# TensorE synchronisation in the attention slots: PSUM ring claims for the final unit, and the ordering of the shared transpose and output bank between units

A Trainium2 kernel in raw Bass, reviewed for correctness before it was run.

## The reference

~~~python
import numpy as np
import jax
import jax.numpy as jnp
def _softmax(x, axis=-1):
    return jax.nn.softmax(x, axis=axis)
def _gelu(x):
    return jax.nn.gelu(x, approximate=True)
def _silu(x):
    return jax.nn.silu(x)
def _sigmoid(x):
    return jax.nn.sigmoid(x)
def _layernorm(x, axis=-1, eps=1e-05):
    m = jnp.mean(x, axis=axis, keepdims=True)
    v = jnp.var(x, axis=axis, keepdims=True)
    return (x - m) / jnp.sqrt(v + eps)
def _scatter_add(tgt, idx, src, axis=0):
    return tgt.at[idx].add(src)
def _segment_sum(src, seg, n):
    return jax.ops.segment_sum(src, seg, n)
kernel_name = 'mk_pixart_seq_d1_seqx_r4_915f68'
def setup_inputs(seed: int=0):
    np.random.seed(seed)
    _w = jnp.asarray
    def _rec_inputs():
        import jax
        import jax.numpy as jnp
        _rk = jax.random.key(seed)
        x = -0.0005207 + 1.001 * jax.random.normal(jax.random.fold_in(_rk, 1), (4, 512, 256), jnp.float32)
        _lenS = 512 - jax.random.randint(jax.random.fold_in(_rk, 7), (4,), 0, max(1, 512 // 4) + 1, jnp.int32)
        _lenS2 = 512 - jax.random.randint(jax.random.fold_in(_rk, 8), (4,), 0, max(1, 512 // 4) + 1, jnp.int32)
        cond_1024 = 0.000887014 + 1.03683 * jax.random.normal(jax.random.fold_in(_rk, 11), (4, 256), jnp.float32)
        _ctx_768P = jax.random.normal(jax.random.fold_in(_rk, 12), (4, 16, 192), jnp.float32)
        _ctx_768c = jax.random.dirichlet(jax.random.fold_in(_rk, 512), 0.3 * jnp.ones((16,), jnp.float32), (4, 512))
        _ctx_768t = jnp.einsum('bsk,bkd->bsd', _ctx_768c, _ctx_768P)
        _ctx_768t = _ctx_768t * jax.lax.rsqrt(jnp.mean(jnp.square(_ctx_768t)) + 1e-12) * 0.953939
        ctx_768 = 0.000599585 + 1.00006 * (_ctx_768t + 0.3 * jax.random.normal(jax.random.fold_in(_rk, 612), (4, 512, 192), jnp.float32))
        return (x, cond_1024, ctx_768)
    x, cond_1024, ctx_768 = _rec_inputs()
    def _L0_xcond_setup():
        import jax, jax.numpy as jnp
        import numpy as np
        B, N, M = (2, 256, 128)
        D, H, DH = (256, 16, 64)
        MID = H * DH
        DC = 192
        MULT = 4
        EPS = 1e-05
        def _ln(x, w, b):
            mu = jnp.mean(x, -1, keepdims=True)
            var = jnp.mean((x - mu) ** 2, -1, keepdims=True)
            return (x - mu) * jax.lax.rsqrt(var + EPS) * w + b
        def _sincos(n, d):
            inv = 1.0 / 10000.0 ** (jnp.arange(0, d, 2, dtype=jnp.float32) / d)
            ang = jnp.arange(n, dtype=jnp.float32)[:, None] * inv[None, :]
            return (jnp.sin(ang), jnp.cos(ang))
        def _rope(x, sin, cos):
            s = sin[None, None]
            c = cos[None, None]
            xe = x[..., ::2]
            xo = x[..., 1::2]
            re = xe * c - xo * s
            ro = xe * s + xo * c
            return jnp.stack((re, ro), axis=-1).reshape(x.shape)
        def _heads(t):
            b, n, _ = t.shape
            return t.reshape(b, n, H, DH).transpose(0, 2, 1, 3)
        def _attn(xq, ctx, wq, wkv, wo, bo):
            q = _heads(xq @ wq)
            k, v = jnp.split(ctx @ wkv, 2, axis=-1)
            k = _heads(k)
            v = _heads(v)
            sq, cq = _sincos(q.shape[2], DH)
            sk, ck = _sincos(k.shape[2], DH)
            q = _rope(q, sq, cq)
            k = _rope(k, sk, ck)
            sim = jnp.einsum('bhnd,bhmd->bhnm', q, k) * DH ** (-0.5)
            a = jax.nn.softmax(sim, axis=-1)
            o = jnp.einsum('bhnm,bhmd->bhnd', a, v)
            o = o.transpose(0, 2, 1, 3).reshape(xq.shape[0], xq.shape[1], MID)
            return o @ wo + bo
        def _adaln(x, c, lw, lb, gw, gb, bw, bb):
            g = (c @ gw + gb)[:, None, :]
            bt = (c @ bw + bb)[:, None, :]
            return _ln(x, lw, lb) * (1.0 + g) + bt
        ks = jax.random.split(jax.random.key(seed), 24)
        s = 0.02
        inp = {'x': jax.random.normal(ks[0], (B, N, D), jnp.float32), 'cond': jax.random.normal(ks[1], (B, D), jnp.float32), 'context': jax.random.normal(ks[2], (B, M, DC), jnp.float32), 'ln1_w': jnp.ones((D,), jnp.float32), 'ln1_b': jnp.zeros((D,), jnp.float32), 'g1_w': jax.random.normal(ks[3], (D, D), jnp.float32) * s, 'g1_b': jnp.zeros((D,), jnp.float32), 'b1_w': jax.random.normal(ks[4], (D, D), jnp.float32) * s, 'b1_b': jnp.zeros((D,), jnp.float32), 'ln2_w': jnp.ones((D,), jnp.float32), 'ln2_b': jnp.zeros((D,), jnp.float32), 'g2_w': jax.random.normal(ks[5], (D, D), jnp.float32) * s, 'g2_b': jnp.zeros((D,), jnp.float32), 'b2_w': jax.random.normal(ks[6], (D, D), jnp.float32) * s, 'b2_b': jnp.zeros((D,), jnp.float32), 'sa_wq': jax.random.normal(ks[7], (D, MID), jnp.float32) * s, 'sa_wkv': jax.random.normal(ks[8], (D, 2 * MID), jnp.float32) * s, 'sa_wo': jax.random.normal(ks[9], (MID, D), jnp.float32) * s, 'sa_bo': jnp.zeros((D,), jnp.float32), 'ca_lnc_w': jnp.ones((DC,), jnp.float32), 'ca_lnc_b': jnp.zeros((DC,), jnp.float32), 'ca_wq': jax.random.normal(ks[10], (D, MID), jnp.float32) * s, 'ca_wkv': jax.random.normal(ks[11], (DC, 2 * MID), jnp.float32) * s, 'ca_wo': jax.random.normal(ks[12], (MID, D), jnp.float32) * s, 'ca_bo': jnp.zeros((D,), jnp.float32), 'ff_w1': jax.random.normal(ks[13], (D, MULT * D), jnp.float32) * s, 'ff_b1': jnp.zeros((MULT * D,), jnp.float32), 'ff_w2': jax.random.normal(ks[14], (MULT * D, D), jnp.float32) * s, 'ff_b2': jnp.zeros((D,), jnp.float32)}
        return inp
    _L0_xcond_all = _L0_xcond_setup()
    _L0_xcond_in = {k: v for k, v in _L0_xcond_all.items() if k in ('ln1_w', 'ln1_b', 'g1_w', 'g1_b', 'b1_w', 'b1_b', 'ln2_w', 'ln2_b', 'g2_w', 'g2_b', 'b2_w', 'b2_b', 'sa_wq', 'sa_wkv', 'sa_wo', 'sa_bo', 'ca_lnc_w', 'ca_lnc_b', 'ca_wq', 'ca_wkv', 'ca_wo', 'ca_bo', 'ff_w1', 'ff_b1', 'ff_w2', 'ff_b2')}
    del _L0_xcond_all
    return {'x': x, 'cond_1024': cond_1024, 'ctx_768': ctx_768, 'L0_xcond_ln1_w': _L0_xcond_in['ln1_w'], 'L0_xcond_ln1_b': _L0_xcond_in['ln1_b'], 'L0_xcond_g1_w': _L0_xcond_in['g1_w'], 'L0_xcond_g1_b': _L0_xcond_in['g1_b'], 'L0_xcond_b1_w': _L0_xcond_in['b1_w'], 'L0_xcond_b1_b': _L0_xcond_in['b1_b'], 'L0_xcond_ln2_w': _L0_xcond_in['ln2_w'], 'L0_xcond_ln2_b': _L0_xcond_in['ln2_b'], 'L0_xcond_g2_w': _L0_xcond_in['g2_w'], 'L0_xcond_g2_b': _L0_xcond_in['g2_b'], 'L0_xcond_b2_w': _L0_xcond_in['b2_w'], 'L0_xcond_b2_b': _L0_xcond_in['b2_b'], 'L0_xcond_sa_wq': _L0_xcond_in['sa_wq'], 'L0_xcond_sa_wkv': _L0_xcond_in['sa_wkv'], 'L0_xcond_sa_wo': _L0_xcond_in['sa_wo'], 'L0_xcond_sa_bo': _L0_xcond_in['sa_bo'], 'L0_xcond_ca_lnc_w': _L0_xcond_in['ca_lnc_w'], 'L0_xcond_ca_lnc_b': _L0_xcond_in['ca_lnc_b'], 'L0_xcond_ca_wq': _L0_xcond_in['ca_wq'], 'L0_xcond_ca_wkv': _L0_xcond_in['ca_wkv'], 'L0_xcond_ca_wo': _L0_xcond_in['ca_wo'], 'L0_xcond_ca_bo': _L0_xcond_in['ca_bo'], 'L0_xcond_ff_w1': _L0_xcond_in['ff_w1'], 'L0_xcond_ff_b1': _L0_xcond_in['ff_b1'], 'L0_xcond_ff_w2': _L0_xcond_in['ff_w2'], 'L0_xcond_ff_b2': _L0_xcond_in['ff_b2']}
def reference(x, cond_1024, ctx_768, L0_xcond_ln1_w, L0_xcond_ln1_b, L0_xcond_g1_w, L0_xcond_g1_b, L0_xcond_b1_w, L0_xcond_b1_b, L0_xcond_ln2_w, L0_xcond_ln2_b, L0_xcond_g2_w, L0_xcond_g2_b, L0_xcond_b2_w, L0_xcond_b2_b, L0_xcond_sa_wq, L0_xcond_sa_wkv, L0_xcond_sa_wo, L0_xcond_sa_bo, L0_xcond_ca_lnc_w, L0_xcond_ca_lnc_b, L0_xcond_ca_wq, L0_xcond_ca_wkv, L0_xcond_ca_wo, L0_xcond_ca_bo, L0_xcond_ff_w1, L0_xcond_ff_b1, L0_xcond_ff_w2, L0_xcond_ff_b2):
    import jax
    import jax.numpy as jnp
    def _L0_xcond_ref(x, cond, context, ln1_w, ln1_b, g1_w, g1_b, b1_w, b1_b, ln2_w, ln2_b, g2_w, g2_b, b2_w, b2_b, sa_wq, sa_wkv, sa_wo, sa_bo, ca_lnc_w, ca_lnc_b, ca_wq, ca_wkv, ca_wo, ca_bo, ff_w1, ff_b1, ff_w2, ff_b2):
        import jax, jax.numpy as jnp
        import numpy as np
        B, N, M = (2, 256, 128)
        D, H, DH = (256, 16, 64)
        MID = H * DH
        DC = 192
        MULT = 4
        EPS = 1e-05
        def _ln(x, w, b):
            mu = jnp.mean(x, -1, keepdims=True)
            var = jnp.mean((x - mu) ** 2, -1, keepdims=True)
            return (x - mu) * jax.lax.rsqrt(var + EPS) * w + b
        def _sincos(n, d):
            inv = 1.0 / 10000.0 ** (jnp.arange(0, d, 2, dtype=jnp.float32) / d)
            ang = jnp.arange(n, dtype=jnp.float32)[:, None] * inv[None, :]
            return (jnp.sin(ang), jnp.cos(ang))
        def _rope(x, sin, cos):
            s = sin[None, None]
            c = cos[None, None]
            xe = x[..., ::2]
            xo = x[..., 1::2]
            re = xe * c - xo * s
            ro = xe * s + xo * c
            return jnp.stack((re, ro), axis=-1).reshape(x.shape)
        def _heads(t):
            b, n, _ = t.shape
            return t.reshape(b, n, H, DH).transpose(0, 2, 1, 3)
        def _attn(xq, ctx, wq, wkv, wo, bo):
            q = _heads(xq @ wq)
            k, v = jnp.split(ctx @ wkv, 2, axis=-1)
            k = _heads(k)
            v = _heads(v)
            sq, cq = _sincos(q.shape[2], DH)
            sk, ck = _sincos(k.shape[2], DH)
            q = _rope(q, sq, cq)
            k = _rope(k, sk, ck)
            sim = jnp.einsum('bhnd,bhmd->bhnm', q, k) * DH ** (-0.5)
            a = jax.nn.softmax(sim, axis=-1)
            o = jnp.einsum('bhnm,bhmd->bhnd', a, v)
            o = o.transpose(0, 2, 1, 3).reshape(xq.shape[0], xq.shape[1], MID)
            return o @ wo + bo
        def _adaln(x, c, lw, lb, gw, gb, bw, bb):
            g = (c @ gw + gb)[:, None, :]
            bt = (c @ bw + bb)[:, None, :]
            return _ln(x, lw, lb) * (1.0 + g) + bt
        attn_in = _adaln(x, cond, ln1_w, ln1_b, g1_w, g1_b, b1_w, b1_b)
        x = _attn(attn_in, attn_in, sa_wq, sa_wkv, sa_wo, sa_bo) + x
        cross_in = _adaln(x, cond, ln1_w, ln1_b, g1_w, g1_b, b1_w, b1_b)
        ctx_n = _ln(context, ca_lnc_w, ca_lnc_b)
        x = _attn(cross_in, ctx_n, ca_wq, ca_wkv, ca_wo, ca_bo) + x
        ffn_in = _adaln(x, cond, ln2_w, ln2_b, g2_w, g2_b, b2_w, b2_b)
        h = jax.nn.gelu(ffn_in @ ff_w1 + ff_b1, approximate=False)
        x = h @ ff_w2 + ff_b2 + x
        return x
    x = _L0_xcond_ref(x, cond_1024, ctx_768, L0_xcond_ln1_w, L0_xcond_ln1_b, L0_xcond_g1_w, L0_xcond_g1_b, L0_xcond_b1_w, L0_xcond_b1_b, L0_xcond_ln2_w, L0_xcond_ln2_b, L0_xcond_g2_w, L0_xcond_g2_b, L0_xcond_b2_w, L0_xcond_b2_b, L0_xcond_sa_wq, L0_xcond_sa_wkv, L0_xcond_sa_wo, L0_xcond_sa_bo, L0_xcond_ca_lnc_w, L0_xcond_ca_lnc_b, L0_xcond_ca_wq, L0_xcond_ca_wkv, L0_xcond_ca_wo, L0_xcond_ca_bo, L0_xcond_ff_w1, L0_xcond_ff_b1, L0_xcond_ff_w2, L0_xcond_ff_b2)
    return x
_drawn_inputs = setup_inputs
def setup_inputs(seed=0):
    import zlib
    import numpy as np
    out = dict(_drawn_inputs(seed))
    spreads = {'L0_xcond_ln1_w': (1.0, 0.6),
     'L0_xcond_ln1_b': (0.0, 0.384),
     'L0_xcond_g1_b': (0.0, 0.8),
     'L0_xcond_b1_b': (0.0, 0.358),
     'L0_xcond_ln2_w': (1.0, 0.6),
     'L0_xcond_ln2_b': (0.0, 0.618),
     'L0_xcond_g2_b': (0.0, 0.693),
     'L0_xcond_b2_b': (0.0, 0.764),
     'L0_xcond_sa_bo': (0.0, 0.1),
     'L0_xcond_ca_lnc_w': (1.0, 0.6),
     'L0_xcond_ca_lnc_b': (0.0, 0.531),
     'L0_xcond_ca_bo': (0.0, 0.1),
     'L0_xcond_ff_b1': (0.0, 0.271),
     'L0_xcond_ff_b2': (0.0, 0.1)}
    factors = {'L0_xcond_g1_w': 7.83, 'L0_xcond_sa_wq': 8.0, 'L0_xcond_ca_wq': 8.0}
    for name, (base, spread) in spreads.items():
        noise = np.random.default_rng([zlib.crc32(name.encode()), seed]).standard_normal(out[name].shape)
        drawn = base * np.exp(spread * noise) if base else spread * noise
        out[name] = jnp.asarray(drawn.astype(out[name].dtype))
    for name, factor in factors.items():
        out[name] = (out[name] * factor).astype(out[name].dtype)
    return out
~~~

## The kernel before

This version failed with a data race:

~~~text
PsumBankConflict: PSUM bank conflict (core 0): PE WRITE(ps) and the earlier DVE READ(ps) both use PSUM bank 6, partitions 0-31, and nothing orders them: the earlier instruction is DVE instruction #188 and engine PE is only synchronized with DVE instructions through #186. Two engines may not access one 2048-byte PSUM bank within the same 32-partition quadrant at the same time, reads included and whether or not their bytes overlap (here partitions 0-127 on DVE and 0-127 on PE): the bank is one single-ported RAM per partition and the hardware does not arbitrate. On trn2 the NEFF runs to completion and NRT reports TRAINIUM_NC_ERROR_TYPE_PSUM_COLLISION (NRT_EXEC_COMPLETED_WITH_ERR, code 1004), a colliding read can return corrupted data and a colliding Activation or DVE write is mostly dropped; measured for every pairing of a PE write, an Activation read or write and a DVE read or write in one block, clean across quadrants and across banks. Order the two with a semaphore wait, or put them on different banks. (neuron-cc's scheduler fences such pairs, in a pass concourse does not run; Tile serializes the accesses to each PSUM bank.)
Prior Instruction I-5405 : DVE TensorTensor wait:S[o_projected]>=R[DVE_tmp_5332] out=[dt.float32@x_set+512:[[4096, 128], [1, 512]]] in=[dt.float32@ps_set+3072:[[4096, 128], [1, 512]], dt.float32@x_set+512:[[4096, 128], [1, 512]]] op=AluOpType.add  update:S[o_added]++1
[cut]
~~~

~~~python
import concourse.bass as bass
from concourse import mybir
from contextlib import ExitStack
F32 = mybir.dt.float32
F32R = mybir.dt.float32r
I32 = mybir.dt.int32
ALU = mybir.AluOpType
ACT = mybir.ActivationFunctionType
AX = mybir.AxisListType
NB = 4
N = 512
TT = N // 128
D = 256
KT = D // 128
DC = 192
CK = DC // KT
DH = 64
H = 16
NP = H // 2
FF = 4 * D
FT = FF // 128
EPS = 1e-5
NEWTON = 3
RSQRT_GUESS = float(0x5F3759DF)
QKV = 3 * 128
WQKV = KT * QKV
WPACK = WQKV + D
T_BLOCKS = 2 * TT
S_TILES = 2 * TT
X_ROUNDS = 4
AHEAD = 5
RING = (("T", 0), ("S", 5), ("T", 1), ("S", 6), ("T", 2), ("S", 7), ("T", 3), ("S", 8),
        ("S", 9), ("T", 4), ("T", 5), ("S", 10), ("T", 6), ("S", 11), ("T", 7), ("S", 12))
CROSS = NP
def build(nc, x_d, ctx_d, pack_d, cond_d, ada_d, cols_d, ctxln_d, rows_d, w1_d, w2_d, rope_d, out_d):
    stack = ExitStack()
    with stack:
        attention_only = ExitStack()
        def sb(name, shape, dt=F32, where=stack):
            return where.enter_context(nc.sbuf_tensor(name, shape, dt))
        def sem(name):
            return stack.enter_context(nc.semaphore(name))
        x = sb("x", [128, NB, TT, D])
        xn_hi = sb("xn_hi", [128, NB, KT, N], F32R)
        xn_lo = sb("xn_lo", [128, NB, KT, N], F32R)
        ident = sb("ident", [128, 128])
        zero = sb("zero", [128, 1])
        cols = sb("cols", [128, 8 * KT + FT])
        cond = sb("cond", [128, KT, NB])
        ada_scale = sb("ada_scale", [128, 2, KT, NB])
        ada_shift = sb("ada_shift", [128, 2, KT, NB])
        ada_g1 = sb("ada_g1", [128, 2, KT, NB])
        ada_gb = sb("ada_gb", [128, 2, KT, NB])
        bias_rows = sb("bias_rows", [128, 3, D])
        stats = sb("stats", [128, TT, 6])
        mean_var = sb("mean_var", [128, TT, 2])
        rstd = sb("rstd", [128, TT])
        var_eps = sb("var_eps", [128, TT])
        newton = sb("newton", [128, TT])
        z = sb("z", [128, TT, D])
        y = sb("y", [128, N])
        def asb(name, shape, dt=F32):
            return sb(name, shape, dt, attention_only)
        ctx_hi = asb("ctx_hi", [128, NB, KT, N], F32R)
        ctx_lo = asb("ctx_lo", [128, NB, KT, N], F32R)
        ctx_in = asb("ctx_rows", [128, NB - 1, TT, DC])
        ctx_ln = asb("ctx_ln", [CK, 2, KT])
        ada_w = asb("ada_w", [128, 4, KT, D])
        rope = asb("rope", [128, 2, TT, 4, DH])
        w_raw = asb("w_raw", [128, WPACK])
        w_hi = asb("w_hi", [128, WQKV], F32R)
        w_lo = asb("w_lo", [128, WQKV], F32R)
        wo_hi = asb("wo_hi", [128, D], F32R)
        wo_lo = asb("wo_lo", [128, D], F32R)
        rot_a = asb("rot_a", [128, 2, 4, DH])
        rot_b = asb("rot_b", [128, 2, 4, DH])
        rotated = asb("rotated", [128, TT, 4, 2, DH])
        q_hi = asb("q_hi", [128, 2, 2, N], F32R)
        q_lo = asb("q_lo", [128, 2, 2, N], F32R)
        k_parts = asb("k_parts", [128, 2, 2, N], F32R)
        v = asb("v", [128, NB, TT, 128])
        probs = asb("probs", [128, S_TILES, N])
        probs_t = asb("probs_t", [128, T_BLOCKS, N])
        neg_max = asb("neg_max", [128, 2, S_TILES])
        row_sum = asb("row_sum", [128, 2, S_TILES])
        row_inv = asb("row_inv", [128, 2, S_TILES])
        o_hi = asb("o_hi", [128, N], F32R)
        o_lo = asb("o_lo", [128, N], F32R)
        attention_only.close()
        w1_hi = sb("w1_hi", [128, KT, FF], F32R)
        w1_lo = sb("w1_lo", [128, KT, FF], F32R)
        w2_hi = sb("w2_hi", [128, FT, D], F32R)
        w2_lo = sb("w2_lo", [128, FT, D], F32R)
        w1_raw = sb("w1_raw", [128, KT, FF])
        w2_raw = sb("w2_raw", [128, FT, D])
        hid = sb("hid", [128, 4, N])
        hid_hi = sb("hid_hi", [128, 4, N], F32R)
        hid_lo = sb("hid_lo", [128, 4, N], F32R)
        ps = stack.enter_context(nc.psum_tensor("ps", [128, 8, N], F32))
        def ring_ps(kind, n):
            return ps[:, RING.index((kind, n if kind == "T" or n >= AHEAD else n + S_TILES)) % 4, :]
        av_ps = ps[:, 4, :]
        proj_ps = (ps[:, 5, :], ps[:, 7, :])
        side_ps = ps[:, 6, :]
        out_ps = (av_ps, side_ps)
        ada_in = sem("ada_in")
        cols_in = sem("cols_in")
        rope_in = sem("rope_in")
        rows_in = sem("rows_in")
        x_in = [sem(f"x_in{b}") for b in range(NB)]
        ctx_loaded = sem("ctx_loaded")
        ident_ready = sem("ident_ready")
        zero_ready = sem("zero_ready")
        ada_mm = sem("ada_mm")
        ada_step = sem("ada_step")
        ln_step = sem("ln_step")
        ln_turned = sem("ln_turned")
        ln_scaled = sem("ln_scaled")
        ln_rounded = sem("ln_rounded")
        ln_split = sem("ln_split")
        biased = sem("biased")
        w_loaded = sem("w_loaded")
        w_step = sem("w_step")
        w_split = sem("w_split")
        wo_step = sem("wo_step")
        wo_split = sem("wo_split")
        projected = sem("projected")
        roped = sem("roped")
        v_ready = sem("v_ready")
        rot_ready = sem("rot_ready")
        qk_turned = sem("qk_turned")
        qk_high = sem("qk_high")
        qk_low = sem("qk_low")
        scored = sem("scored")
        maxed = sem("maxed")
        exped = sem("exped")
        inverted = sem("inverted")
        normed = sem("normed")
        turned = sem("turned")
        probs_t_ready = sem("probs_t_ready")
        averaged = sem("averaged")
        o_high = sem("o_high")
        o_low = sem("o_low")
        o_projected = sem("o_projected")
        o_added = sem("o_added")
        ffw_loaded = sem("ffw_loaded")
        ffw_high = sem("ffw_high")
        ffw_split = sem("ffw_split")
        hid_mm = sem("hid_mm")
        hid_ready = sem("hid_ready")
        hid_rounded = sem("hid_rounded")
        hid_split = sem("hid_split")
        y_step = sem("y_step")
        y_added = sem("y_added")
        stored = sem("stored")
        X, C = 0, 1
        order = [(X, b, 0) for b in range(NB)]
        after_self = {0: [(C, 0)], 1: [(C, 1), (X, 0)], 2: [(C, 2), (X, 1)], 3: [(C, 3), (X, 2)], 4: [(X, 3)]}
        after_cross = {1: [(X, 0)], 2: [(X, 1)], 3: [(X, 2)], 4: [(X, 3)]}
        for slots, ada in ((after_self, 0), (after_cross, 1)):
            for s in sorted(slots):
                order += [(kind, b, ada) for kind, b in slots[s]]
        place = {}
        for n, (kind, b, ada) in enumerate(order):
            place[(kind, b, len([1 for o in order[:n] if o[0] == kind and o[1] == b]))] = n
        def norms(phase, s):
            which = (after_self, after_cross)[phase].get(s, [])
            return [place[(kind, b, (phase + 1) if kind == X else 0)] for kind, b in which]
        def x_norms_before(n):
            return sum(1 for kind, _, _ in order[:n] if kind == X)
        UNITS = 4 * 2 * NP
        X_READ = 3 * TT + 2 + 3 * NEWTON
        def run_slots(eng, slot, norm):
            done = NB
            for phase in range(2):
                first = phase * NP
                with eng.Fori(first, first + NP - 1) as w:
                    for b in range(NB):
                        slot(w * 4 + b, b, w, phase, (phase, phase), [], done)
                w = first + NP - 1
                for b in range(NB):
                    ahead = tuple(phase if b + k < NB else (1 if phase == 0 else None) for k in (1, 2))
                    lns = norms(phase, b)
                    slot(4 * w + b, b, w, phase, ahead, lns, done)
                    done += len(lns)
                for n in norms(phase, NB):
                    norm(n)
                    done += 1
        def if_any(which, step):
            return step if which is not None else lambda *args: None
        def source(n):
            kind, b, _ = order[n]
            return (x[:, b, :, :], 128) if kind == X else (ctx_in[:, b % (NB - 1), :, :], CK)
        ADA_STEPS = 4 * 2 * KT
        block = stack.enter_context(nc.Block())
        @block.sync
        def _(sp):
            sp.dma_start(x[:, 0, :, :], x_d[0].rearrange("(t p) d -> p t d", p=128)).then_inc(x_in[0], 16)
            sp.dma_start(w_raw[:, :], pack_d[0]).then_inc(w_loaded, 16)
            for b in range(1, NB):
                sp.dma_start(x[:, b, :, :], x_d[b].rearrange("(t p) d -> p t d", p=128)).then_inc(x_in[b], 16)
            for b in range(NB - 1):
                sp.dma_start(ctx_in[:, b, :, :], ctx_d[b].rearrange("(t p) d -> p t d", p=128))\
                  .then_inc(ctx_loaded, 16)
            for first, end in ((1, NP + 1), (NP + 1, 2 * NP)):
                with sp.Fori(first, end) as w:
                    sp.wait_ge(w_split, w)
                    sp.wait_ge(wo_split, w)
                    sp.dma_start(w_raw[:, :], pack_d[bass.ds(w, 1), :, :].rearrange("a p c -> p (a c)"))\
                      .then_inc(w_loaded, 16)
                if first == 1:
                    sp.wait_ge(ln_split, 2 * place[(C, 0, 0)] + 2)
                    sp.dma_start(ctx_in[:, 0, :, :], ctx_d[NB - 1].rearrange("(t p) d -> p t d", p=128))\
                      .then_inc(ctx_loaded, 16)
            sp.wait_ge(ln_split, 2 * place[(C, NB - 1, 0)] + 2)
            sp.dma_start(w1_raw[:, :, :], w1_d).then_inc(ffw_loaded, 16)
            sp.dma_start(w2_raw[:, :, :], w2_d).then_inc(ffw_loaded, 16)
            with sp.Fori(0, NB) as b:
                sp.wait_ge(y_added, b + 1)
                sp.dma_start(out_d[bass.ds(b, 1), :, :].rearrange("a (t p) d -> p (a t) d", p=128),
                             x[:, bass.ds(b, 1), :, :].rearrange("p a t d -> p (a t) d")).then_inc(stored, 16)
            sp.wait_ge(stored, 16 * NB)
        @block.gpsimd
        def _(pool):
            pool.memset(ident[:, :], 0.0).then_inc(ident_ready, 1)
            pool.memset(zero[:, :], 0.0).then_inc(zero_ready, 1)
            pool.wait_ge(ident_ready, 1)
            pool.affine_select(out=ident[:, :], in_=ident[:, :], compare_op=ALU.not_equal, fill=1.0,
                               base=0, pattern=[[-1, 128]], channel_multiplier=1).then_inc(ident_ready, 1)
            def split_wo(w):
                raw = w_raw[:, WQKV:WPACK]
                pool.tensor_tensor(wo_hi[:, :], raw, zero[:, :].broadcast_to([128, D]), ALU.add).then_inc(wo_step, 1)
                pool.wait_ge(wo_step, w + 1)
                pool.tensor_tensor(wo_lo[:, :], raw, wo_hi[:, :], ALU.subtract)\
                    .then_inc(wo_split, 1)
            def add_rotation(u, tt):
                pool.wait_ge(roped, 4 * u + tt + 1)
                a = rot_a[:, tt % 2, :, :].unsqueeze(2).broadcast_to([128, 4, 2, DH])
                c = rot_b[:, tt % 2, :, :].unsqueeze(2).broadcast_to([128, 4, 2, DH])
                pool.tensor_tensor(rotated[:, tt, :, :, :], a, c, ALU.add).then_inc(rot_ready, 1)
            def add_bias(n):
                kind, b, _ = order[n]
                if kind == X:
                    k = sum(1 for kind, _, _ in order[:n] if kind == X) // NB
                    pool.wait_ge(ln_step, X_READ * (n + 1))
                    pool.tensor_tensor(x[:, b, :, :], x[:, b, :, :],
                                       bias_rows[:, k, :].unsqueeze(1).broadcast_to([128, TT, D]),
                                       ALU.add).then_inc(biased, 1)
            pool.wait_ge(zero_ready, 1)
            for tt in range(TT):
                add_rotation(0, tt)
            pool.wait_ge(rows_in, 16)
            for n in range(NB):
                add_bias(n)
            pool.wait_ge(qk_turned, X_ROUNDS)
            for tt in range(TT):
                add_rotation(1, tt)
            def slot(u, b, w, phase, ahead, lns, done):
                for tt in range(TT):
                    if ahead[1] is not None:
                        if tt == 0:
                            pool.wait_ge(qk_turned, 4 * u + 8)
                        add_rotation(u + 2, tt)
                    if tt == 0 and b == 0:
                        pool.wait_ge(w_loaded, 16 * w + 16)
                        split_wo(w)
                for n in lns:
                    add_bias(n)
            run_slots(pool, slot, add_bias)
        @block.scalar
        def _(act):
            act.dma_start(cond[:, :, :], cond_d).then_inc(ada_in, 16)
            act.dma_start(ada_w[:, :, :, :], ada_d).then_inc(ada_in, 16)
            act.dma_start(cols[:, :], cols_d).then_inc(cols_in, 16)
            act.dma_start(ctx_ln[:, :, :], ctxln_d).then_inc(cols_in, 16)
            act.dma_start(rope[:, :, :, :, :], rope_d).then_inc(rope_in, 16)
            act.dma_start(bias_rows[:, :, :], rows_d.partition_broadcast(128)).then_inc(rows_in, 16)
            def norm(n):
                kind, b, ada = order[n]
                rows = source(n)[1]
                for r in range(KT):
                    act.wait_ge(ln_turned, 2 * n + r + 1)
                    if 2 * n + r > 0:
                        act.wait_ge(ln_split, 2 * n + r)
                    if kind == X:
                        scale, shift = ada_scale[:, ada, r, b:b + 1], ada_shift[:, ada, r, b:b + 1]
                    else:
                        scale, shift = ctx_ln[:, 0, r:r + 1], ctx_ln[:, 1, r:r + 1]
                    act.activation(y[0:rows, :], side_ps[0:rows, :], ACT.Identity, bias=shift, scale=scale)\
                       .then_inc(ln_scaled, 1)
            def keep_v(u, b, tt):
                act.wait_ge(projected, 4 * u + tt + 1)
                act.copy(v[:, b, tt, :], proj_ps[tt % 2][:, 2 * 128:QKV]).then_inc(v_ready, 1)
            def high(u, par, r):
                act.wait_ge(qk_turned, 4 * u + r + 1)
                dst = (k_parts if r % 2 else q_hi)[:, par, r // 2, :]
                act.copy(dst, side_ps).then_inc(qk_high, 1)
            def exp(u, par, i):
                act.wait_ge(maxed, 8 * u + i + 1)
                act.activation(probs[:, i, :], ring_ps("S", i), ACT.Exp, bias=neg_max[:, par, i:i + 1],
                               accum_out=row_sum[:, par, i:i + 1]).then_inc(exped, 1)
            def keep_turned(u, j):
                act.wait_ge(turned, 8 * u + j + 1)
                act.copy(probs_t[:, j, :], ring_ps("T", j)).then_inc(probs_t_ready, 1)
            def round_w(w):
                act.wait_ge(w_loaded, 16 * w + 16)
                act.copy(w_hi[:, :], w_raw[:, 0:WQKV]).then_inc(w_step, 1)
            round_w(0)
            act.wait_ge(cols_in, 32)
            act.wait_ge(ada_step, ADA_STEPS)
            norm(0)
            for tt in range(TT):
                keep_v(0, 0, tt)
            for r in range(X_ROUNDS):
                high(0, 0, r)
            for n in range(1, NB):
                norm(n)
            for tt in range(TT):
                keep_v(1, 1, tt)
            for i in range(AHEAD):
                exp(0, 0, i)
            def slot(u, b, w, phase, ahead, lns, done):
                par = b % 2
                v2 = if_any(ahead[1], lambda tt: keep_v(u + 2, (b + 2) % NB, tt))
                hi1 = if_any(ahead[0], lambda r: high(u + 1, 1 - par, r))
                e1 = if_any(ahead[0], lambda i: exp(u + 1, 1 - par, i))
                keep_turned(u, 0)
                exp(u, par, 5)
                keep_turned(u, 1)
                exp(u, par, 6)
                hi1(0)
                keep_turned(u, 2)
                exp(u, par, 7)
                v2(0)
                hi1(1)
                keep_turned(u, 3)
                v2(1)
                e1(0)
                hi1(2)
                e1(1)
                keep_turned(u, 4)
                keep_turned(u, 5)
                hi1(3)
                e1(2)
                keep_turned(u, 6)
                v2(2)
                e1(3)
                keep_turned(u, 7)
                e1(4)
                act.wait_ge(averaged, 4 * u + 4)
                act.copy(o_hi[:, :], av_ps).then_inc(o_high, 1)
                v2(3)
                if b == 1 and not (isinstance(w, int) and w == 2 * NP - 1):
                    round_w(w + 1)
                for n in lns:
                    norm(n)
            run_slots(act, slot, norm)
            act.wait_ge(projected, 4 * UNITS)
            act.wait_ge(ffw_loaded, 32)
            act.copy(w1_hi[:, :, :], w1_raw[:, :, :]).then_inc(ffw_high, 1)
            act.copy(w2_hi[:, :, :], w2_raw[:, :, :]).then_inc(ffw_high, 1)
            with act.Fori(0, NB) as b:
                for f in range(FT):
                    act.wait_ge(hid_mm, 8 * b + f + 1)
                    if f >= 4:
                        act.wait_ge(hid_split, 8 * b + f - 3)
                    act.activation(hid[:, f % 4, :], ps[:, f % 4, :], ACT.Gelu,
                                   bias=cols[:, 8 * KT + f:8 * KT + f + 1]).then_inc(hid_ready, 1)
        @block.tensor
        def _(pe):
            pe.wait_ge(ada_in, 32)
            for m in range(4):
                for kt in range(KT):
                    for kc in range(KT):
                        mm = pe.matmul(proj_ps[1][:, (m * KT + kt) * NB:(m * KT + kt + 1) * NB],
                                       ada_w[:, m, kc, kt * 128:(kt + 1) * 128], cond[:, kc, :],
                                       start=(kc == 0), stop=(kc == KT - 1))
            mm.then_inc(ada_mm, 1)
            pe.wait_ge(ident_ready, 2)
            def parts(out, a_hi, a_lo, b_hi, b_lo, first=True, last=True):
                pe.matmul(out, a_hi, b_hi, start=first, stop=False)
                pe.matmul(out, a_hi, b_lo, start=False, stop=False)
                return pe.matmul(out, a_lo, b_hi, start=False, stop=last)
            def norm(n):
                rows = source(n)[1]
                pe.wait_ge(ln_step, X_READ * (n + 1))
                for r in range(KT):
                    if 2 * n + r > 0:
                        pe.wait_ge(ln_scaled, 2 * n + r)
                    for tt in range(TT):
                        mm = pe.transpose(side_ps[0:rows, tt * 128:(tt + 1) * 128],
                                          z[:, tt, r * rows:(r + 1) * rows], ident[:, :])
                    mm.then_inc(ln_turned, 1)
            def project(u, b, w, phase, tt, first=False):
                cut = slice(tt * 128, (tt + 1) * 128)
                if tt == 0:
                    pe.wait_ge(ln_split, 2 * place[(X, b, phase)] + 2)
                    pe.wait_ge(w_split, w + 1)
                if not (first and tt < 2):
                    pe.wait_ge(roped, 4 * u + tt - 1)
                out = proj_ps[tt % 2]
                if phase == 0:
                    for kt in range(KT):
                        c = slice(kt * QKV, (kt + 1) * QKV)
                        mm = parts(out[:, 0:QKV], xn_hi[:, b, kt, cut], xn_lo[:, b, kt, cut],
                                   w_hi[:, c], w_lo[:, c], kt == 0, kt == KT - 1)
                else:
                    if tt == 0:
                        pe.wait_ge(ln_split, 2 * place[(C, b, 0)] + 2)
                    for kt in range(KT):
                        c = slice(kt * 128, (kt + 1) * 128)
                        parts(out[:, 0:128], xn_hi[:, b, kt, cut], xn_lo[:, b, kt, cut],
                              w_hi[:, c], w_lo[:, c], kt == 0, kt == KT - 1)
                    for kt in range(KT):
                        c = slice(KT * 128 + kt * 256, KT * 128 + (kt + 1) * 256)
                        mm = parts(out[:, 128:QKV], ctx_hi[0:CK, b, kt, cut], ctx_lo[0:CK, b, kt, cut],
                                   w_hi[0:CK, c], w_lo[0:CK, c], kt == 0, kt == KT - 1)
                mm.then_inc(projected, 1)
            def turn_qk(u, r, done, first=False):
                if r == 0:
                    pe.wait_ge(rot_ready, 4 * u + 4)
                    pe.wait_ge(ln_scaled, 2 * done)
                if not (first and r == 0):
                    pe.wait_ge(qk_low, 4 * u + r)
                for tt in range(TT):
                    mm = pe.transpose(side_ps[:, tt * 128:(tt + 1) * 128],
                                      rotated[:, tt, 2 * (r % 2) + r // 2, :, :].rearrange("p a d -> p (a d)"), ident[:, :])
                mm.then_inc(qk_turned, 1)
            def claim(kind, n, u):
                pos = RING.index((kind, n))
                before, m = RING[pos - 4]
                count = 8 * u + m + (1 if pos >= 4 else -7)
                if not (pos < 4 and before == "T") and not (isinstance(u, int) and count <= 0):
                    pe.wait_ge(exped if before == "S" else probs_t_ready, count)
                return ps[:, pos % 4, :]
            def score(u, par, i):
                h, cut = i // TT, slice(i % TT * 128, (i % TT + 1) * 128)
                if i % TT == 0:
                    pe.wait_ge(qk_low, 4 * u + 2 * h + 2)
                bank = claim("S", i, u) if i >= AHEAD else claim("S", i + S_TILES, u - 1)
                pe.matmul(bank, q_hi[:, par, h, cut], k_parts[:, par, h, :], start=True, stop=False)
                pe.matmul(bank, q_lo[:, par, h, cut], k_parts[:, par, h, :], start=False, stop=True)\
                  .then_inc(scored, 1)
            def turn_probs(u, j):
                h, kt = divmod(j, TT)
                if kt == 0:
                    pe.wait_ge(normed, 8 * u + TT * h + TT)
                bank = claim("T", j, u)
                for qt in range(TT):
                    mm = pe.transpose(bank[:, qt * 128:(qt + 1) * 128],
                                      probs[:, TT * h + qt, kt * 128:(kt + 1) * 128], ident[:, :])
                mm.then_inc(turned, 1)
            def average(u, b, kt):
                if kt == 0:
                    pe.wait_ge(v_ready, 4 * u + 4)
                pe.wait_ge(probs_t_ready, 8 * u + TT + kt + 1)
                for h in range(2):
                    mm = pe.matmul(av_ps[DH * h:DH * h + DH, :], v[:, b, kt, DH * h:DH * h + DH],
                                   probs_t[:, TT * h + kt, :], start=(kt == 0), stop=(kt == TT - 1))
                mm.then_inc(averaged, 1)
            def project_out(u, w, r):
                if r == 0:
                    pe.wait_ge(o_low, u + 1)
                    pe.wait_ge(wo_split, w + 1)
                for t in range(2):
                    cut = slice((2 * r + t) * 128, (2 * r + t + 1) * 128)
                    mm = parts(out_ps[r][:, t * D:(t + 1) * D], o_hi[:, cut], o_lo[:, cut], wo_hi[:, :], wo_lo[:, :])
                mm.then_inc(o_projected, 1)
            norm(0)
            for tt in range(TT):
                project(0, 0, 0, 0, tt, first=True)
            for r in range(X_ROUNDS):
                turn_qk(0, r, 1, first=True)
            pe.wait_ge(qk_low, X_ROUNDS)
            for n in range(1, NB):
                norm(n)
            for tt in range(TT):
                project(1, 1, 0, 0, tt)
            for i in range(AHEAD):
                score(0, 0, i)
            def slot(u, b, w, phase, ahead, lns, done):
                par, w2 = b % 2, (w if b < NB - 2 else w + 1)
                j2 = if_any(ahead[1], lambda tt: project(u + 2, (b + 2) % NB, w2, ahead[1], tt))
                x1 = if_any(ahead[0], lambda r: turn_qk(u + 1, r, done))
                s1 = if_any(ahead[0], lambda i: score(u + 1, 1 - par, i))
                turn_probs(u, 0)
                score(u, par, 5)
                turn_probs(u, 1)
                score(u, par, 6)
                x1(0)
                turn_probs(u, 2)
                score(u, par, 7)
                j2(0)
                x1(1)
                turn_probs(u, 3)
                j2(1)
                s1(0)
                x1(2)
                s1(1)
                turn_probs(u, 4)
                turn_probs(u, 5)
                x1(3)
                average(u, b, 0)
                s1(2)
                turn_probs(u, 6)
                j2(2)
                average(u, b, 1)
                s1(3)
                turn_probs(u, 7)
                average(u, b, 2)
                s1(4)
                average(u, b, 3)
                j2(3)
                if lns:
                    pe.wait_ge(qk_low, 4 * u + (8 if ahead[0] is not None else 4))
                for n in lns:
                    norm(n)
                if lns:
                    pe.wait_ge(ln_scaled, 2 * (lns[-1] + 1))
                for r in range(2):
                    project_out(u, w, r)
            run_slots(pe, slot, norm)
            pe.wait_ge(ffw_split, 2)
            pe.wait_ge(ln_split, 2 * len(order))
            with pe.Fori(0, NB) as b:
                def hidden(f):
                    if f >= 4:
                        pe.wait_ge(hid_ready, 8 * b + f - 3)
                    cut = slice(f * 128, (f + 1) * 128)
                    for kt in range(KT):
                        hi = xn_hi[:, bass.ds(b, 1), kt, :].rearrange("p a n -> p (a n)")
                        lo = xn_lo[:, bass.ds(b, 1), kt, :].rearrange("p a n -> p (a n)")
                        mm = parts(ps[:, f % 4, :], w1_hi[:, kt, cut], w1_lo[:, kt, cut], hi, lo,
                                   kt == 0, kt == KT - 1)
                    mm.then_inc(hid_mm, 1)
                def down(f):
                    pe.wait_ge(hid_split, 8 * b + f + 1)
                    for tt in range(TT):
                        out = ps[:, 4 + tt // 2, tt % 2 * D:(tt % 2 + 1) * D]
                        cut = slice(tt * 128, (tt + 1) * 128)
                        hi, lo = hid_hi[:, f % 4, cut], hid_lo[:, f % 4, cut]
                        for n, (a, c) in enumerate(((hi, w2_hi), (hi, w2_lo), (lo, w2_hi))):
                            mm = pe.matmul(out, a, c[:, f, :], start=(f == 0 and n == 0 and tt % 2 == 0),
                                           stop=(f == FT - 1 and n == 2), skip_group_check=True)
                    mm.then_inc(y_step, 1)
                hidden(0)
                hidden(1)
                for f in range(FT):
                    if f + 2 < FT:
                        hidden(f + 2)
                    down(f)
        @block.vector
        def _(dve):
            dve.wait_ge(ada_mm, 1)
            dve.wait_ge(cols_in, 32)
            def gamma(a, kt, beta=0):
                at = ((2 * a + beta) * KT + kt) * NB
                return proj_ps[1][:, at:at + NB]
            def col(j, kt):
                return cols[:, j * KT + kt:j * KT + kt + 1]
            sets = [(a, kt) for a in range(2) for kt in range(KT)]
            for a, kt in sets:
                dve.tensor_scalar(ada_g1[:, a, kt, :], gamma(a, kt), col(4 * a + 2, kt), 1.0, ALU.add, ALU.add)\
                   .then_inc(ada_step, 1)
            dve.wait_ge(ada_step, len(sets))
            for a, kt in sets:
                dve.scalar_tensor_tensor(ada_gb[:, a, kt, :], ada_g1[:, a, kt, :], col(4 * a + 1, kt),
                                         gamma(a, kt, 1), ALU.mult, ALU.add).then_inc(ada_step, 1)
            for a, kt in sets:
                dve.tensor_scalar(ada_scale[:, a, kt, :], ada_g1[:, a, kt, :], col(4 * a, kt), None, ALU.mult)\
                   .then_inc(ada_step, 1)
            dve.wait_ge(ada_step, 2 * len(sets))
            for a, kt in sets:
                dve.tensor_scalar(ada_shift[:, a, kt, :], ada_gb[:, a, kt, :], col(4 * a + 3, kt), None, ALU.add)\
                   .then_inc(ada_step, 1)
            def norm(n):
                kind, b, _ = order[n]
                src, rows = source(n)
                if (kind, b) == (C, NB - 1):
                    dve.wait_ge(ctx_loaded, 16 * NB)
                sublayer = sum(1 for other in order[:n] if other[0] == X) // NB
                if kind == X and sublayer > 0:
                    dve.wait_ge(o_added, 2 * (4 * (NP * sublayer - 1) + b) + 2)
                for tt in range(TT):
                    dve.bn_stats(stats[:, tt, :], src[:, tt, :]).then_inc(ln_step, 1)
                dve.wait_ge(ln_step, X_READ * n + TT)
                for tt in range(TT):
                    dve.bn_aggr(mean_var[:, tt, :], stats[:, tt, :]).then_inc(ln_step, 1)
                dve.wait_ge(ln_step, X_READ * n + 2 * TT)
                dve.tensor_scalar(var_eps[:, :], mean_var[:, :, 1], EPS, None, ALU.add).then_inc(ln_step, 1)
                at = X_READ * n + 2 * TT + 1
                dve.wait_ge(ln_step, at)
                dve.tensor_scalar(rstd[:, :].bitcast(I32), var_eps[:, :].bitcast(I32), -0.5, RSQRT_GUESS,
                                  ALU.mult, ALU.add).then_inc(ln_step, 1)
                for _ in range(NEWTON):
                    dve.wait_ge(ln_step, at + 1)
                    dve.tensor_tensor(newton[:, :], rstd[:, :], rstd[:, :], ALU.mult).then_inc(ln_step, 1)
                    dve.wait_ge(ln_step, at + 2)
                    dve.scalar_tensor_tensor(newton[:, :], newton[:, :], -0.5, var_eps[:, :], ALU.mult, ALU.mult)\
                       .then_inc(ln_step, 1)
                    dve.wait_ge(ln_step, at + 3)
                    dve.scalar_tensor_tensor(rstd[:, :], newton[:, :], 1.5, rstd[:, :], ALU.add, ALU.mult)\
                       .then_inc(ln_step, 1)
                    at += 3
                dve.wait_ge(ln_step, at + 1)
                for tt in range(TT):
                    dve.tensor_scalar(z[:, tt, 0:KT * rows], src[:, tt, :], mean_var[:, tt, 0:1],
                                      rstd[:, tt:tt + 1], ALU.subtract, ALU.mult).then_inc(ln_step, 1)
                hi, lo = (xn_hi, xn_lo) if kind == X else (ctx_hi, ctx_lo)
                for r in range(KT):
                    dve.wait_ge(ln_scaled, 2 * n + r + 1)
                    dve.tensor_copy(hi[0:rows, b, r, :], y[0:rows, :]).then_inc(ln_rounded, 1)
                    dve.wait_ge(ln_rounded, 2 * n + r + 1)
                    dve.tensor_tensor(lo[0:rows, b, r, :], y[0:rows, :], hi[0:rows, b, r, :], ALU.subtract)\
                       .then_inc(ln_split, 1)
            def rotate(u, tt):
                dve.wait_ge(v_ready, 4 * u + tt + 1)
                if tt >= 2:
                    dve.wait_ge(rot_ready, 4 * u + tt - 1)
                qk = proj_ps[tt % 2][:, 0:2 * 128].rearrange("p (g d) -> p g d", g=4)
                dve.tensor_tensor(rot_a[:, tt % 2, :, :], qk, rope[:, 0, tt, :, :], ALU.mult)
                swapped = proj_ps[tt % 2][:, 0:2 * 128].rearrange("p (g s d) -> p g s d", g=4, s=2)[:, :, ::-1, :]
                dve.tensor_tensor(rot_b[:, tt % 2, :, :].rearrange("p g (s d) -> p g s d", s=2), swapped,
                                  rope[:, 1, tt, :, :].rearrange("p g (s d) -> p g s d", s=2), ALU.mult)\
                   .then_inc(roped, 1)
            def low(u, par, r):
                dve.wait_ge(qk_high, 4 * u + r + 1)
                h = r // 2
                if r % 2 == 0:
                    dve.tensor_tensor(q_lo[:, par, h, :], side_ps, q_hi[:, par, h, :], ALU.subtract)\
                       .then_inc(qk_low, 1)
                else:
                    k = k_parts[DH:128, par, h, :]
                    dve.tensor_tensor(k, side_ps[DH:128, :], k, ALU.subtract).then_inc(qk_low, 1)
            def peak(u, par, i):
                dve.wait_ge(scored, 8 * u + i + 1)
                dve.tensor_reduce(neg_max[:, par, i:i + 1], ring_ps("S", i), AX.X, ALU.max, negate=True)\
                   .then_inc(maxed, 1)
            def invert(u, par, h):
                dve.wait_ge(exped, 8 * u + TT * h + TT)
                cut = slice(TT * h, TT * h + TT)
                dve.reciprocal(row_inv[:, par, cut], row_sum[:, par, cut]).then_inc(inverted, 1)
            def normalise(u, par, i):
                if i % TT == 0:
                    dve.wait_ge(inverted, 2 * u + i // TT + 1)
                dve.tensor_scalar(probs[:, i, :], probs[:, i, :], row_inv[:, par, i:i + 1], None, ALU.mult)\
                   .then_inc(normed, 1)
            def low_w(w):
                dve.wait_ge(w_step, w + 1)
                dve.tensor_tensor(w_lo[:, :], w_raw[:, 0:WQKV], w_hi[:, :], ALU.subtract).then_inc(w_split, 1)
            low_w(0)
            dve.wait_ge(x_in[0], 16)
            norm(0)
            dve.wait_ge(rope_in, 16)
            for tt in range(TT):
                rotate(0, tt)
            for r in range(X_ROUNDS):
                low(0, 0, r)
            for n in range(1, NB):
                dve.wait_ge(x_in[n], 16)
                norm(n)
            dve.wait_ge(ctx_loaded, 16 * (NB - 1))
            for tt in range(TT):
                rotate(1, tt)
            for i in range(AHEAD):
                peak(0, 0, i)
            invert(0, 0, 0)
            for i in range(TT):
                normalise(0, 0, i)
            def slot(u, b, w, phase, ahead, lns, done):
                par, nxt = b % 2, (b + 1) % 2
                rot2 = if_any(ahead[1], lambda tt: rotate(u + 2, tt))
                lo1 = if_any(ahead[0], lambda r: low(u + 1, nxt, r))
                p1 = if_any(ahead[0], lambda i: peak(u + 1, nxt, i))
                n1 = if_any(ahead[0], lambda i: normalise(u + 1, nxt, i))
                peak(u, par, 5)
                peak(u, par, 6)
                lo1(0)
                peak(u, par, 7)
                rot2(0)
                lo1(1)
                invert(u, par, 1)
                for i in range(TT, S_TILES):
                    normalise(u, par, i)
                p1(0)
                rot2(1)
                lo1(2)
                p1(1)
                lo1(3)
                p1(2)
                rot2(2)
                p1(3)
                p1(4)
                if ahead[0] is not None:
                    invert(u + 1, nxt, 0)
                n1(0)
                n1(1)
                dve.wait_ge(o_high, u + 1)
                dve.tensor_tensor(o_lo[:, :], av_ps, o_hi[:, :], ALU.subtract).then_inc(o_low, 1)
                n1(2)
                n1(3)
                rot2(3)
                if b == 1 and not (isinstance(w, int) and w == 2 * NP - 1):
                    low_w(w + 1)
                for n in lns:
                    norm(n)
                dve.wait_ge(biased, NB * phase + b + 1)
                for r in range(2):
                    dve.wait_ge(o_projected, 2 * u + r + 1)
                    rows = x[:, b, 2 * r:2 * r + 2, :]
                    dve.tensor_tensor(rows, out_ps[r].rearrange("p (t d) -> p t d", d=D), rows, ALU.add)\
                       .then_inc(o_added, 1)
            run_slots(dve, slot, norm)
            dve.wait_ge(ffw_high, 1)
            dve.tensor_tensor(w1_lo[:, :, :], w1_raw[:, :, :], w1_hi[:, :, :], ALU.subtract).then_inc(ffw_split, 1)
            dve.wait_ge(ffw_high, 2)
            dve.tensor_tensor(w2_lo[:, :, :], w2_raw[:, :, :], w2_hi[:, :, :], ALU.subtract).then_inc(ffw_split, 1)
            dve.wait_ge(biased, 3 * NB)
            with dve.Fori(0, NB) as b:
                for f in range(FT):
                    dve.wait_ge(hid_ready, 8 * b + f + 1)
                    if f >= 4:
                        dve.wait_ge(y_step, 8 * b + f - 3)
                    dve.tensor_copy(hid_hi[:, f % 4, :], hid[:, f % 4, :]).then_inc(hid_rounded, 1)
                    dve.wait_ge(hid_rounded, 8 * b + f + 1)
                    dve.tensor_tensor(hid_lo[:, f % 4, :], hid[:, f % 4, :], hid_hi[:, f % 4, :], ALU.subtract)\
                       .then_inc(hid_split, 1)
                dve.wait_ge(y_step, 8 * b + 8)
                rows = x[:, bass.ds(b, 1), :, :].rearrange("p a t d -> p (a t d)")
                dve.tensor_tensor(rows, ps[:, 4:6, :].rearrange("p a n -> p (a n)"), rows, ALU.add)\
                   .then_inc(y_added, 1)
def rotation_table():
    import numpy as np
    inv = np.float32(1.0) / np.float32(10000.0) ** (np.arange(0, DH, 2, dtype=np.float32) / np.float32(DH))
    angle = np.arange(N, dtype=np.float32)[:, None] * inv[None, :]
    cos, sin = np.cos(angle), np.sin(angle)
    both = np.stack([np.concatenate([cos, cos], 1), np.concatenate([-sin, sin], 1)])
    both = both.reshape(2, TT, 128, 1, DH).transpose(2, 0, 1, 3, 4)
    factor = np.array([DH ** -0.5] * 2 + [1.0] * 2, np.float32).reshape(1, 1, 1, 4, 1)
    return np.ascontiguousarray(both * factor, np.float32)
def kernel(**inputs):
    import numpy as np
    import concourse.bacc as bacc
    from concourse.bass_utils import run_bass_kernel_spmd
    def get(name):
        return np.asarray(inputs[name if name in inputs else "L0_xcond_" + name])
    def by_rows(a, tiles):
        return a.reshape(tiles, -1, a.shape[-1]).transpose(1, 0, 2)
    def pairs(a, apart):
        a = a.reshape(-1, NP, 2, DH // 2, 2) if apart else a.reshape(-1, NP, 2, 2, DH // 2)
        if apart:
            a = a.transpose(0, 1, 2, 4, 3)
        return a.reshape(-1, NP, 128).transpose(1, 0, 2)
    mid = H * DH
    pack = np.zeros((2 * NP, 128, WPACK), np.float32)
    for first, kind in ((0, "sa"), (CROSS, "ca")):
        wq, wkv, wo = get(kind + "_wq"), get(kind + "_wkv"), get(kind + "_wo")
        q, k, v = pairs(wq, True), pairs(wkv[:, :mid], True), pairs(wkv[:, mid:], False)
        for p in range(NP):
            if first == 0:
                qkv = by_rows(np.concatenate([q[p], k[p], v[p]], 1), KT)
                pack[p, :, 0:WQKV] = qkv.reshape(128, WQKV)
            else:
                pack[first + p, :, 0:KT * 128] = by_rows(q[p], KT).reshape(128, KT * 128)
                kv = by_rows(np.concatenate([k[p], v[p]], 1), KT)
                pack[first + p, 0:CK, KT * 128:WQKV] = kv.reshape(CK, KT * 256)
            pack[first + p, :, WQKV:WPACK] = wo[p * 128:(p + 1) * 128]
    columns = [get(n).reshape(KT, 128).T for n in
               ("ln1_w", "ln1_b", "g1_b", "b1_b", "ln2_w", "ln2_b", "g2_b", "b2_b")]
    columns.append(get("ff_b1").reshape(FT, 128).T)
    arrays = {
        "x_dram": get("x"),
        "ctx_dram": get("ctx_768"),
        "pack_dram": pack,
        "cond_dram": by_rows(get("cond_1024").T, KT),
        "ada_dram": np.stack([by_rows(get(n), KT) for n in ("g1_w", "b1_w", "g2_w", "b2_w")], 1),
        "cols_dram": np.concatenate(columns, 1),
        "ctxln_dram": np.stack([get(n).reshape(KT, CK).T for n in ("ca_lnc_w", "ca_lnc_b")], 1),
        "rows_dram": np.stack([get(n) for n in ("sa_bo", "ca_bo", "ff_b2")]),
        "w1_dram": by_rows(get("ff_w1"), KT),
        "w2_dram": by_rows(get("ff_w2"), FT),
        "rope_dram": rotation_table(),
    }
    arrays = {n: np.ascontiguousarray(a) for n, a in arrays.items()}
    nc = bacc.Bacc("TRN2", target_bir_lowering=False, num_devices=1)
    args = [nc.dram_tensor(n, a.shape, mybir.dt.from_np(a.dtype), kind="ExternalInput").ap()
            for n, a in arrays.items()]
    out = nc.dram_tensor("out", (NB, N, D), F32, kind="ExternalOutput").ap()
    build(nc, *args, out)
    return run_bass_kernel_spmd(nc, [arrays], core_ids=[0]).results[0]["out"]
~~~

## The change

The change orders TensorE's writes to PSUM bank 6 behind VectorE's residual add from the previous slot. It does so by having TensorE wait for an early score maximum of the current unit before it starts the next unit's q/k transposes. It also adapts the score and transpose ring for the last unit, where no scores for a following unit are issued, so that a claim looks back to the bank's true previous user. Everything else in the pipelined self-attention, cross-attention and FFN schedule stays as it was.

~~~diff
--- before.py
+++ after.py
@@ -427,10 +427,14 @@
                                       rotated[:, tt, 2 * (r % 2) + r // 2, :, :].rearrange("p a d -> p (a d)"), ident[:, :])
                 mm.then_inc(qk_turned, 1)
             def claim(kind, n, u):
                 pos = RING.index((kind, n))
-                before, m = RING[pos - 4]
-                count = 8 * u + m + (1 if pos >= 4 else -7)
+                prior = pos - 4
+                if isinstance(u, int) and u == UNITS - 1 and prior >= 0 and RING[prior][0] == "S" \
+                        and RING[prior][1] >= S_TILES:
+                    prior -= 4
+                before, m = RING[prior]
+                count = 8 * u + m + (1 if prior >= 0 else -7)
                 if not (pos < 4 and before == "T") and not (isinstance(u, int) and count <= 0):
                     pe.wait_ge(exped if before == "S" else probs_t_ready, count)
                 return ps[:, pos % 4, :]
             def score(u, par, i):
@@ -486,8 +490,9 @@
                 turn_probs(u, 0)
                 score(u, par, 5)
                 turn_probs(u, 1)
                 score(u, par, 6)
+                pe.wait_ge(maxed, 8 * u + AHEAD + 1)
                 x1(0)
                 turn_probs(u, 2)
                 score(u, par, 7)
                 j2(0)
~~~

## The check

The check is the build for the chip, then a run in the instruction-level simulator with its race detector on. The run must end, and the outputs must be finite and agree with the reference within bounds. The ways it can end:

A. it passes
B. a data race: two accesses to the same memory (SBUF, PSUM or DRAM) that nothing orders, a PSUM bank conflict among them
C. a semaphore race: a wait that different increments can meet, or an increment or clear that is not ordered with a wait and can change what the wait sees
D. deadlock or hang: instructions wait on each other for ever, whether the build finds the cycle, the simulator stops, or the run times out
E. NaN or inf turns up in an output or on the way
F. wrong values: finite, but they differ from the reference by more than the check allows
G. a read of memory that was never written or still holds another tile's data, or an access out of bounds
H. the build refuses the kernel: no space, an operand or instruction that the hardware rules do not allow, or a check of the builder such as low-precision accumulation
I. the chip stops the program with an error

## The review, before the run

**Bank 6 (`side_ps`), the reported conflict.** DVE instruction #188 is the `r=1` residual add of unit 0. It comes after 155 prelude instructions and is the last of the 33 in slot 0. The colliding write is `x1(0)` of slot 1.

The new line `pe.wait_ge(maxed, 8 * u + AHEAD + 1)` asks for 8u+6. Units count peaks 0 to 4 in slot u-1 and 5 to 7 in slot u, so the increment to 8u+6 is `peak(u, par, 5)`. That is DVE's first instruction of slot u, after both adds of slot u-1. The wait is unconditional, so it also protects the `norm` transposes of slot 63, where `x1` does nothing.

**Can the new wait hang?** `peak(u,5)` needs `scored` at 8u+6, and `score(u, par, 5)` stands before the wait in PE order. DVE's tail of slot u-1 needs `j2(3)`, `norm` and `project_out` of slot u-1, all earlier on PE. It also needs `biased`, which GpSimd raises without anything later from PE. There is no cycle.

**Other users of bank 6.**
- `norm` waits for `qk_low` at 4u+8, or 4u+4 in the last unit (256, the total).
- `project_out` waits for `ln_scaled`, or in slots without norms for `o_low`, which DVE raises after `lo1(3)`.
- The trailing norms (n=11 and n=15) wait for `ln_step`, which DVE raises after its adds.

**Ring banks 0 to 3.** PE's order in a slot matches `RING`. Each claim's count was checked:
- S5 waits for 8u+4 and S6 for 8u+5.
- T4 waits for 8u+8.
- S8 waits for 8u+7 and S9 for `probs_t_ready` 8u+3.
- T6 waits for `exped` 8u+10.

The skipped T claims (T0 and T1) are covered by `average` kt=2 and kt=3 of the previous unit.

**Last unit, u=63.** S8 to S12 are not issued. Without the change T6 would wait for `exped` 514, while only 512 are ever made. Now `prior` moves from 8 (S9) to 4 (T2), which is the same bank 0, and the wait is `probs_t_ready` 507. T4, T5 and T7 look back to S7, T3 and T5, all issued. S5 and S6 keep negative positions and refer to scores made in slot 62. `score(63, i)` with i below `AHEAD` claims with u=62, so it is unaffected. In the loops `u` is an expression, and `isinstance` keeps the branch out.

**Banks 4, 5 and 7.** `average(u+1)` now follows the `maxed` wait, so bank 4's add is ordered. `project` waits for `roped` two tiles back, and `rotate` itself waits for `v_ready`, so both readers are covered. ACT and DVE reads of one bank are serialised by `maxed`, `qk_high`, `o_high` and `v_ready`.

**Unrolled slots.** In slots 28 to 31 the C and X norms come in the order n=4 to 10 on every engine, with the trailing n=11 after them. `o_added` thresholds of 58 to 64 fit. `project(32)` in slot 30 needs X0's norm from slot 29. The ctx tile 3 load follows C0's `ln_split`, and DVE waits for 64. `w_loaded`, `w_split` and `wo_split` run to 16 units without a circular wait.

**Reused SBUF.** `w1_raw` and `w2_raw` fall on `ctx_in`, `ctx_ln` and `ada_w`, which are dead after C3's `ln_split`, and they end before `rope`. `w1_hi` and its neighbours fall on `ctx_hi` and `ctx_lo`, after `projected` reaches 256. `hid*` is written only after `ffw_split`.

**FFN.** Banks 0 to 3 and 4 to 5 are ordered by `hid_ready`, `hid_split` and `y_step`. Within a bank only the even `tt` sets `start`. Under the written-bits rule of the Trainium skill (PSUM), the odd half therefore overwrites first and then accumulates.

**Numerics.** High/low splits, the doubled q against k high/low, rope order, softmax and bias placement agree with the reference. No uninitialised read was found: ctx work stays within 96 partitions.

**Least trust:** the slots with norms and the phase change (u=28 to 32). The earlier run stopped at slot 1, so nothing past it has run.

Chances: A 86%, B 5%, C 1%, D 3%, E 0.5%, F 3%, G 0.5%, H 0.5%, I 0.5%.

Forecast: A

## The result

The version passed the check.

## Why

**Bank 6, the earlier conflict.** The earlier run decides what was missing. Its message names DVE #188, reading `ps_set+3072`, and says PE is synchronized only "through #186".

DVE issues 155 instructions before its first slot and 33 in slot 0. So #188 is the `r=1` residual add of unit 0, and #186 is the second multiply of `rot2(3)`. PE reaches #186 by way of GpSimd: in slot 1, `turn_qk(2, 0)` waits `rot_ready` for 12, and that addition waits `roped` for 12. The write is therefore `x1(0)` of slot 1, with two adds behind it unordered.

The new line `pe.wait_ge(maxed, 8 * u + AHEAD + 1)` asks for 14 in slot 1. That value comes from `peak(1, 5)`, DVE's instruction #189, just after the add. Every later slot has the same shape.

Two small slips would have broken it:
- A threshold one lower, `8 * u + AHEAD`, is met by `p1(4)` of the slot before (#178 for slot 1). That precedes the add, so the conflict would remain.
- The wait placed ahead of `score(u, par, 5)` would hang. PE would stand at the wait, with that score behind it in PE's order. DVE would stand at `peak(u, par, 5)`, waiting for `scored` from that score, and PE would wait for DVE's `maxed`.

Neither slip was run.

**The other writers of bank 6.**
- `norm` on PE waits `ln_step`, which DVE raises after the adds of the slot before.
- `project_out` is held by `o_low`, raised after `lo1(3)`, or by `ln_scaled` where norms run.

**Bank 4.** `average` follows the new wait. It also follows `turn_probs(u, 4)`, which waits `normed` for 8u+8, raised by DVE in slot u after the adds of slot u-1.

**The ring in unit 63.** S8 to S12 are not issued there. With the old `claim`, T6 at position 12 looked back to S9 and waited `exped` for 8·63+10 = 514. ACT raises it only 64·8 = 512 times, so PE would have stopped for ever.

The step `prior -= 4` reaches T2 and asks `probs_t_ready` for 507, which is met. Order does not hang on this wait: `average(u, b, 0)`, which comes earlier on PE, already asks for 8u+5 = 509. The edit removes a count that cannot be reached. The loops pass `u` as an expression, so `isinstance(u, int)` leaves them unchanged. `score(63, i)` with i below `AHEAD` claims with 62 and keeps its old waits; S5 to S7 claim with 63, but for S5 and S6 `prior` is negative and for S7 it is S5's position, so their waits are the old ones too.

**What the evidence does not settle.** The earlier run stopped at slot 1, so the hang in unit 63 is counted from the code and not run. No run has only one of the two edits. The pass covers the whole kernel at once; it shows neither how close the values came to the bounds nor what the added wait costs in time.

## On a chip

The simulator pass does not show how ScalarE's `Exp` and `Gelu` tables, or the `F32R` splits, come out on silicon. The Trainium skill (ScalarE: Activation LUTs) reports measured `exp` errors of up to 165 ULP; for `F32R` nothing is shown. The PSUM ordering rests on semaphores in the code.

## The review in hindsight

The forecast was right. Two steps decided it. The review counted the DVE stream (155 + 33) to place #188 as the `r=1` add of slot 0, then matched the new threshold 8u+6 to `peak(u, par, 5)`, "DVE's first instruction of slot u". And it counted the unreachable 514 against 512 in unit 63, which shows why the second edit is there.

It closed the hang question by code order: `score(u, par, 5)` stands before the wait. It did not use the message's #186. Tracing that number through `roped` and `rot_ready` would have confirmed `x1(0)` from the tool's side as well.

One small imprecision: the new wait is said to protect the `norm` transposes of slot 63 and the bank 4 add. Both were already ordered, by `ln_step` and by `normed` at 8u+8. This does not change the conclusion.

## What to carry to other kernels

When a race message says an engine is synchronized only through instruction k, count the other engine's stream to name k and the conflicting instruction, then, where that engine's compute instructions raise the new wait's value, check that it is raised by that instruction or a later one and not one increment earlier. Check also that what raises it depends, through any engine, on no work that stands behind the wait in the waiter's own order. Where the last trip leaves out work, recount every wait whose target that work would have raised. The Trainium skill (PSUM) asks for ordering by bank and quadrant, reads included, so in a bank that serves as transpose scratch and as output every reader has to be ordered before the next write; one wait may cover several readers.
